# Start-up path of the attention block: packed weight loads, first-tile layernorm split over the Vector and GpSimd engines, and earlier release of the Q parts to scratch

A Trainium2 kernel in raw Bass, reviewed for correctness before it was run.

## The reference

~~~python
import numpy as np
import jax
import jax.numpy as jnp
def _softmax(x, axis=-1):
    return jax.nn.softmax(x, axis=axis)
def _gelu(x):
    return jax.nn.gelu(x, approximate=True)
def _silu(x):
    return jax.nn.silu(x)
def _sigmoid(x):
    return jax.nn.sigmoid(x)
def _layernorm(x, axis=-1, eps=1e-05):
    m = jnp.mean(x, axis=axis, keepdims=True)
    v = jnp.var(x, axis=axis, keepdims=True)
    return (x - m) / jnp.sqrt(v + eps)
def _scatter_add(tgt, idx, src, axis=0):
    return tgt.at[idx].add(src)
def _segment_sum(src, seg, n):
    return jax.ops.segment_sum(src, seg, n)
kernel_name = 'mk_sandwich_d1_jaxref_r8_6a41fa'
def setup_inputs(seed: int=0):
    np.random.seed(seed)
    _w = jnp.asarray
    def _L0_attn_setup():
        import jax, jax.numpy as jnp
        import numpy as np
        D_MODEL = 128
        NUM_HEADS = 16
        D_K = D_MODEL // NUM_HEADS
        key = jax.random.key(seed)
        ks = jax.random.split(key, 9)
        B, T = (2, 256)
        s = 1.0 / np.sqrt(D_MODEL)
        return {'x': jax.random.normal(ks[0], (B, T, D_MODEL), dtype=jnp.float32), 'w_q': jax.random.normal(ks[1], (D_MODEL, D_MODEL), dtype=jnp.float32) * s, 'b_q': jnp.zeros((D_MODEL,), dtype=jnp.float32), 'w_k': jax.random.normal(ks[2], (D_MODEL, D_MODEL), dtype=jnp.float32) * s, 'b_k': jnp.zeros((D_MODEL,), dtype=jnp.float32), 'w_v': jax.random.normal(ks[3], (D_MODEL, D_MODEL), dtype=jnp.float32) * s, 'b_v': jnp.zeros((D_MODEL,), dtype=jnp.float32), 'w_o': jax.random.normal(ks[4], (D_MODEL, D_MODEL), dtype=jnp.float32) * s, 'b_o': jnp.zeros((D_MODEL,), dtype=jnp.float32)}
    _L0_attn_in = _L0_attn_setup()
    def _L0_ffn_setup():
        import jax, jax.numpy as jnp
        import numpy as np
        HIDDEN = 128
        MOE_INTER = 64
        SHARED_INTER = 256
        N_EXPERTS = 32
        TOP_K = 6
        N_GROUP = 8
        TOPK_GROUP = 4
        ROUTED_SCALE = 2.5
        def _relu2(x):
            return jnp.square(jax.nn.relu(x))
        def _router(x, gate_w, e_bias):
            T = x.shape[0]
            logits = x.astype(jnp.float32) @ gate_w.astype(jnp.float32).T
            scores = jax.nn.sigmoid(logits)
            sc = scores + e_bias[None, :]
            g = sc.reshape(T, N_GROUP, N_EXPERTS // N_GROUP)
            group_scores = jax.lax.top_k(g, 2)[0].sum(-1)
            group_idx = jax.lax.top_k(group_scores, TOPK_GROUP)[1]
            group_mask = jnp.zeros_like(group_scores).at[jnp.arange(T)[:, None], group_idx].set(1.0)
            score_mask = jnp.repeat(group_mask, N_EXPERTS // N_GROUP, axis=1)
            masked = jnp.where(score_mask > 0, sc, 0.0)
            topk_idx = jax.lax.stop_gradient(jax.lax.top_k(masked, TOP_K)[1])
            topk_w = jnp.take_along_axis(scores, topk_idx, axis=1)
            topk_w = topk_w / (topk_w.sum(-1, keepdims=True) + 1e-20)
            topk_w = topk_w * ROUTED_SCALE
            return (topk_idx, topk_w)
        if __name__ == '__main__':
            out = reference(**setup_inputs())
            print(out.shape, out.dtype)
        key = jax.random.key(seed)
        ks = jax.random.split(key, 6)
        s = 0.02
        return {'hidden_states': jax.random.normal(ks[0], (2, 128, HIDDEN), jnp.float32), 'gate_w': jax.random.normal(ks[1], (N_EXPERTS, HIDDEN), jnp.float32) * s, 'e_bias': jnp.zeros((N_EXPERTS,), jnp.float32), 'up_w': jax.random.normal(ks[2], (N_EXPERTS, MOE_INTER, HIDDEN), jnp.float32) * s, 'down_w': jax.random.normal(ks[3], (N_EXPERTS, HIDDEN, MOE_INTER), jnp.float32) * s, 'shared_up_w': jax.random.normal(ks[4], (SHARED_INTER, HIDDEN), jnp.float32) * s, 'shared_down_w': jax.random.normal(ks[5], (HIDDEN, SHARED_INTER), jnp.float32) * s}
    _L0_ffn_in = _L0_ffn_setup()
    _d = {'L0_attn_x': _L0_attn_in['x'], 'L0_attn_w_q': _L0_attn_in['w_q'], 'L0_attn_b_q': _L0_attn_in['b_q'], 'L0_attn_w_k': _L0_attn_in['w_k'], 'L0_attn_b_k': _L0_attn_in['b_k'], 'L0_attn_w_v': _L0_attn_in['w_v'], 'L0_attn_b_v': _L0_attn_in['b_v'], 'L0_attn_w_o': _L0_attn_in['w_o'], 'L0_attn_b_o': _L0_attn_in['b_o'], 'L0_ffn_gate_w': _L0_ffn_in['gate_w'], 'L0_ffn_e_bias': _L0_ffn_in['e_bias'], 'L0_ffn_up_w': _L0_ffn_in['up_w'], 'L0_ffn_down_w': _L0_ffn_in['down_w'], 'L0_ffn_shared_up_w': _L0_ffn_in['shared_up_w'], 'L0_ffn_shared_down_w': _L0_ffn_in['shared_down_w']}
    _x0 = _d['L0_attn_x']
    _d['L0_attn_x'] = jax.random.normal(jax.random.fold_in(jax.random.key(seed), 1), (16, 256, 128), dtype=_x0.dtype)
    del _x0
    return _d
def reference(L0_attn_x, L0_attn_w_q, L0_attn_b_q, L0_attn_w_k, L0_attn_b_k, L0_attn_w_v, L0_attn_b_v, L0_attn_w_o, L0_attn_b_o, L0_ffn_gate_w, L0_ffn_e_bias, L0_ffn_up_w, L0_ffn_down_w, L0_ffn_shared_up_w, L0_ffn_shared_down_w):
    def _L0_attn_ref(x, w_q, b_q, w_k, b_k, w_v, b_v, w_o, b_o):
        import jax, jax.numpy as jnp
        import numpy as np
        D_MODEL = 128
        NUM_HEADS = 16
        D_K = D_MODEL // NUM_HEADS
        B, T, D = x.shape
        H, dk = (NUM_HEADS, D_K)
        def proj(w, b):
            y = jnp.einsum('btd,ed->bte', x, w) + b
            return y.reshape(B, T, H, dk).transpose(0, 2, 1, 3)
        q = proj(w_q, b_q)
        k = proj(w_k, b_k)
        v = proj(w_v, b_v)
        scores = jnp.einsum('bhtd,bhsd->bhts', q, k) / jnp.sqrt(jnp.float32(dk))
        attn = jax.nn.softmax(scores, axis=-1)
        out = jnp.einsum('bhts,bhsd->bhtd', attn, v)
        out = out.transpose(0, 2, 1, 3).reshape(B, T, D)
        return jnp.einsum('btd,ed->bte', out, w_o) + b_o
    def _L0_ffn_ref(hidden_states, gate_w, e_bias, up_w, down_w, shared_up_w, shared_down_w):
        import jax, jax.numpy as jnp
        import numpy as np
        HIDDEN = 128
        MOE_INTER = 64
        SHARED_INTER = 256
        N_EXPERTS = 32
        TOP_K = 6
        N_GROUP = 8
        TOPK_GROUP = 4
        ROUTED_SCALE = 2.5
        def _relu2(x):
            return jnp.square(jax.nn.relu(x))
        def _router(x, gate_w, e_bias):
            T = x.shape[0]
            logits = x.astype(jnp.float32) @ gate_w.astype(jnp.float32).T
            scores = jax.nn.sigmoid(logits)
            sc = scores + e_bias[None, :]
            g = sc.reshape(T, N_GROUP, N_EXPERTS // N_GROUP)
            group_scores = jax.lax.top_k(g, 2)[0].sum(-1)
            group_idx = jax.lax.top_k(group_scores, TOPK_GROUP)[1]
            group_mask = jnp.zeros_like(group_scores).at[jnp.arange(T)[:, None], group_idx].set(1.0)
            score_mask = jnp.repeat(group_mask, N_EXPERTS // N_GROUP, axis=1)
            masked = jnp.where(score_mask > 0, sc, 0.0)
            topk_idx = jax.lax.stop_gradient(jax.lax.top_k(masked, TOP_K)[1])
            topk_w = jnp.take_along_axis(scores, topk_idx, axis=1)
            topk_w = topk_w / (topk_w.sum(-1, keepdims=True) + 1e-20)
            topk_w = topk_w * ROUTED_SCALE
            return (topk_idx, topk_w)
        if __name__ == '__main__':
            out = reference(**setup_inputs())
            print(out.shape, out.dtype)
        B, S, H = hidden_states.shape
        x = hidden_states.reshape(-1, H)
        T = x.shape[0]
        topk_idx, topk_w = _router(x, gate_w, e_bias)
        combine = jnp.zeros((T, N_EXPERTS), topk_w.dtype).at[jnp.arange(T)[:, None], topk_idx].add(topk_w)
        h = _relu2(jnp.einsum('th,eih->tei', x, up_w))
        h = h * combine[:, :, None]
        moe_out = jnp.einsum('tei,ehi->th', h, down_w)
        shared = _relu2(x @ shared_up_w.T) @ shared_down_w.T
        return (moe_out + shared).reshape(B, S, H)
    x = L0_attn_x
    x = x + _layernorm(_L0_attn_ref(_layernorm(x, axis=-1), L0_attn_w_q, L0_attn_b_q, L0_attn_w_k, L0_attn_b_k, L0_attn_w_v, L0_attn_b_v, L0_attn_w_o, L0_attn_b_o), axis=-1)
    x = x + _layernorm(_L0_ffn_ref(_layernorm(x, axis=-1), L0_ffn_gate_w, L0_ffn_e_bias, L0_ffn_up_w, L0_ffn_down_w, L0_ffn_shared_up_w, L0_ffn_shared_down_w), axis=-1)
    return x
_drawn_inputs = setup_inputs
def setup_inputs(seed=0):
    import zlib
    import numpy as np
    out = dict(_drawn_inputs(seed))
    spreads = {'L0_attn_b_q': (0.0, 0.1),
     'L0_attn_b_k': (0.0, 0.1),
     'L0_attn_b_v': (0.0, 0.1),
     'L0_attn_b_o': (0.0, 0.1),
     'L0_ffn_e_bias': (0.0, 0.1)}
    factors = {}
    for name, (base, spread) in spreads.items():
        noise = np.random.default_rng([zlib.crc32(name.encode()), seed]).standard_normal(out[name].shape)
        drawn = base * np.exp(spread * noise) if base else spread * noise
        out[name] = jnp.asarray(drawn.astype(out[name].dtype))
    for name, factor in factors.items():
        out[name] = (out[name] * factor).astype(out[name].dtype)
    return out
~~~

## The kernel before

This version passed the check below.

Parts that the change does not touch are left out, as marked.

~~~python
from contextlib import ExitStack
import numpy as np
import concourse.bass as bass
from concourse import mybir
F32 = mybir.dt.float32
BF16 = mybir.dt.bfloat16
F32R = mybir.dt.float32r
I32 = mybir.dt.int32
ALU = mybir.AluOpType
ACT = mybir.ActivationFunctionType
AX = mybir.AxisListType
P = 128
NB, T, D = 16, 256, 128
H, DK = 16, 8
TH = T // P
NT = NB * TH
NBLK = H // 2
UB = NBLK // 2
NU = 2 * NB
SLOTS = 6
Q_PARTS = (0, 0, 0, 1, 1, 2)
K_PARTS = (0, 1, 2, 0, 1, 0)
QK_ROWS = SLOTS * DK
M_ROWS = 3
DIFF_ROWS = QK_ROWS + M_ROWS
HALF = P // 2
RING = 6
XSLOT = 2
LEAD = 3
S1_RING, S2_RING = 3, 2
SCALE = float(DK) ** -0.5
KEY_HEADS = (1, 0)
VC = 32
E, EI, GROUPS, TOPG, TOPK = 32, 64, 8, 4, 6
ROUTED_SCALE = 2.5
SI = 256
TILE = 512
NTILE = NB * T // TILE
C4 = TILE // P
RBLK = E * EI // P
SBLK = SI // P
FBLK = RBLK + SBLK
HRING = URING = 4
CGROUP, CRING = 2, 4
NGROUP = RBLK // CGROUP
ROOT_SCALE = ROUTED_SCALE ** 0.5
AHEAD = 4
FIRST = TH * AHEAD
ROUTE_AT = ((3, 4, 5, 6, 7, 8, 9, 11),
            (0, 1, 2, 3, 4, 5, 6, 8))
SPREAD_AT = (13, 11)
NORM_Y_AT = ((3, 4, 5, 6), (1, 3, 4, 5))
NORM_X1_AT = ((12, 13, 14, 15), (11, 12, 13, 14))
ROUTE_FIRST = {(NB - 3, 12): 0, (NB - 3, 14): 1, (NB - 2, 1): 2, (NB - 2, 4): 3, (NB - 2, 8): 4, (NB - 2, 9): 5,
               (NB - 2, 10): 6, (NB - 2, 12): 7}
PREP = (5, 8)
NORM_S = (1, 4, 7, 8)
LAG = 3
HIGH_MASK = -(1 << 12)
CUT = TILE // P
NCUT = -(-FBLK // CUT)
CUT_BATCH = 4
EPS = 1e-5
RSQRT_MAGIC = 0x5F3759DF
ONE_TWICE = float(np.array([0x3F803F80], np.uint32).view(np.float32)[0])
LN_LINKS = 5
RT_LINKS = 16
ABSENT, TAKEN = -3.0e38, 3.0e38
class Link:
    def __init__(self, eng, sem, base):
        self.eng, self.sem, self.base, self.n = eng, sem, base, 0
    def __call__(self, instruction):
        self.n += 1
        instruction.then_inc(self.sem, 1)
        self.eng.wait_ge(self.sem, self.base + self.n)
def block_kernel(nc, x, wq, wk, wv, wo, bq, bk, bv, bo, gate, ebias, up, shup, down, shdown,
                 ident_f, ident_b, out):
    with ExitStack() as ctx:
        def sb(name, shape, dt=F32):
            return ctx.enter_context(nc.sbuf_tensor(name, shape, dt))
        def ps(name, shape):
            return ctx.enter_context(nc.psum_tensor(name, shape, F32))
        def sem(name):
            return ctx.enter_context(nc.semaphore(name))
        q_scratch = nc.dram_tensor("q_scratch", (NB, SLOTS, 4, DK, UB, T), BF16).ap()
        k_scratch = nc.dram_tensor("k_scratch", (NB, SLOTS, 4, DK, UB, T), BF16).ap()
        c_scratch = nc.dram_tensor("c_scratch", (NTILE, NGROUP, 2, CGROUP, TILE), F32).ap()
        xbig = sb("xbig", [P, NT, D])
        ybig = sb("ybig", [P, NT, D])
        wq_sb, wk_sb = sb("wq_sb", [P, D]), sb("wk_sb", [P, D])
        wv_sb, wo_sb = sb("wv_sb", [P, D]), sb("wo_sb", [P, D])
        bqk_sb = sb("bqk_sb", [P, 2])
        bv_sb, bo_sb = sb("bv_sb", [P, D]), sb("bo_sb", [P, D])
        gate_sb = sb("gate_sb", [P, E])
        ebias_sb = sb("ebias_sb", [P, C4, E])
        up_hi, up_lo = sb("up_hi", [P, FBLK, P], F32R), sb("up_lo", [P, FBLK, P], F32R)
        down_sb = sb("down_sb", [P, FBLK, D])
        idf, idb = sb("idf", [P, P]), sb("idb", [P, P], BF16)
        stats, stats2, stats3, stats4 = (sb(n, [P, c, 6]) for n, c in (
            ("stats", NT), ("stats2", C4), ("stats3", C4), ("stats4", C4)))
        rs1, nm1 = sb("rs1", [P, NT]), sb("nm1", [P, NT])
        rs2, nm2 = sb("rs2", [P, C4]), sb("nm2", [P, C4])
        rs3, nm3 = sb("rs3", [P, C4]), sb("nm3", [P, C4])
        rs4, nm4 = sb("rs4", [P, C4]), sb("nm4", [P, C4])
        nw_v, nw_t, nw_m, nw_d, nw_h = (sb(f"nw_{n}", [P, NT]) for n in "vtmdh")
        work2, work3, work4 = ([sb(f"work{k}_{n}", [P, C4]) for n in "vtmdh"] for k in (2, 3, 4))
        tiny = sb("tiny", [P, 2])
        power = sb("power", [P, NT])
        xn = sb("xn", [P, TH, D])
        xnT = [sb(f"xnT{i}", [P, T]) for i in range(3)]
        q_parts = [sb(f"q_parts{i}", [P, 3, T], BF16) for i in range(2)]
        k_parts = [sb(f"k_parts{i}", [P, 3, T], BF16) for i in range(2)]
        q_rest, k_rest = sb("q_rest", [P, T]), sb("k_rest", [P, T])
        qp = [sb(f"qp{i}", [P, UB, T], BF16) for i in range(RING)]
        kp = [sb(f"kp{i}", [P, UB, T], BF16) for i in range(RING)]
# ... lines 116 to 135 left out
        G_ALL, E_ALL = GROUPS + 8 - TOPG, E + 8 - TOPK
# ... lines 137 to 156 left out
        pX, pY = ps("pX", [P, TILE]), ps("pY", [P, TILE])
        pXb = pX[:, :].bitcast(BF16)
        pU = [pS1[i][:, :] for i in range(2)] + [pS2[i][:, :, :].rearrange("p a b -> p (a b)") for i in range(2)]
        pF = [pS1[2][:, :], pY[:, :]]
        pN = pO[:, :, :].rearrange("p a b -> p (a b)")
        xq_loaded = [sem(f"xq_loaded{i}") for i in range(3)]
        wqk_loaded = sem("wqk_loaded")
        wa_loaded = sem("wa_loaded")
        wb_loaded = sem("wb_loaded")
        tiny_set = sem("tiny_set")
        preset = sem("preset")
        ones_set = sem("ones_set")
        ln1_done = sem("ln1_done")
        ln1_stats = sem("ln1_stats")
        ln1_rest_done = sem("ln1_rest_done")
        ln1_rest_link = sem("ln1_rest_link")
        ln1_link = sem("ln1_link")
        xn_done = sem("xn_done")
        xnT_done = sem("xnT_done")
        xnT_kept = sem("xnT_kept")
        qk_done = sem("qk_done")
        part1_done = sem("part1_done")
        rest_done = sem("rest_done")
        part2_done = sem("part2_done")
        part3_done = sem("part3_done")
        scratch_done = [sem(f"scratch_done{i}") for i in range(2)]
        packed = [sem(f"packed{i}") for i in range(RING)]
# ... lines 184 to 230 left out
        rect_done = sem("rect_done")
        sq_done = sem("sq_done")
        down_done = sem("down_done")
        fT_kept = sem("fT_kept")
        f_done = sem("f_done")
        ln4_done = sem("ln4_done")
        fn_done = sem("fn_done")
        var4_done, root4_done = sem("var4_done"), sem("root4_done")
        ln4_last = sem("ln4_last")
        ot_done = sem("ot_done")
        ot_last = sem("ot_last")
        stored = [sem(f"stored{i}") for i in range(2)]
        N_WQK, N_WA, N_WB = 5, 5, 9
        N_PARTS = 16 * 6
        Y_ALL = NB
        block = ctx.enter_context(nc.Block())
        def x1_bank(i):
            return pX[:, :] if i < 2 else pF[(i - 1) % 2]
        def part3(eng, wait, b):
            wait(part2_done, b + 1)
            eng.tensor_tensor(q_parts[b % 2][:, 2], q_rest[:, :], q_parts[b % 2][:, 1], ALU.subtract)
            eng.tensor_tensor(k_parts[b % 2][:, 2], k_rest[:, :], k_parts[b % 2][:, 1],
                              ALU.subtract).then_inc(part3_done, 1)
        def norm_chain(eng, wait, link, st, work, rs, nm, before_write=None, fused=False):
            v, t, m, d, half = work
            even, odd = st[:, :, 0:3], st[:, :, 3:6]
            eng.tensor_tensor(d, even[:, :, 1], odd[:, :, 1], ALU.subtract)
            eng.tensor_tensor(m, even[:, :, 1], odd[:, :, 1], ALU.add)
            link(eng.tensor_tensor(v, even[:, :, 2], odd[:, :, 2], ALU.add))
            eng.tensor_tensor(d, d, d, ALU.mult)
            eng.tensor_scalar(m, m, -0.5, None, ALU.mult)
            link(eng.tensor_scalar(v, v, 1.0 / D, EPS, ALU.mult, ALU.add))
            link(eng.tensor_scalar(d, d, 0.25, None, ALU.mult))
            link(eng.tensor_tensor(v, v, d, ALU.add))
            if before_write:
                wait(*before_write)
            if not fused:
                link(eng.tensor_tensor(rs, v, power[:, 0:v.shape[-1]], ALU.pow))
                return eng.tensor_tensor(nm, m, rs, ALU.mult)
            eng.tensor_scalar(half, v, -0.5, None, ALU.mult)
            link(eng.tensor_scalar(rs.bitcast(I32), v.bitcast(I32), -0.5, float(RSQRT_MAGIC), ALU.mult, ALU.add))
            for _ in range(3):
                link(eng.tensor_tensor(t, rs, rs, ALU.mult))
                link(eng.tensor_tensor(t, t, half, ALU.mult))
                link(eng.scalar_tensor_tensor(out=rs, in0=t, scalar=1.5, in1=rs, op0=ALU.add, op1=ALU.mult))
            return eng.tensor_tensor(nm, m, rs, ALU.mult)
        @block.sync
        def _(sp):
            xd = x.rearrange("(n p) d -> p n d", p=P)
            sp.dma_start(xbig[:, 0:TH], xd[:, 0:TH]).then_inc(xq_loaded[0], 16)
            sp.dma_start(idf[:, :], ident_f).then_inc(wqk_loaded, 16)
            sp.dma_start(wq_sb[:, :], wq).then_inc(wqk_loaded, 16)
            sp.dma_start(wk_sb[:, :], wk).then_inc(wqk_loaded, 16)
            sp.dma_start(bqk_sb[:, 0:1], bq.unsqueeze(1)).then_inc(wqk_loaded, 16)
            sp.dma_start(bqk_sb[:, 1:2], bk.unsqueeze(1)).then_inc(wqk_loaded, 16)
            sp.dma_start(xbig[:, TH:FIRST], xd[:, TH:FIRST]).then_inc(xq_loaded[1], 16)
            sp.dma_start(wv_sb[:, :], wv).then_inc(wa_loaded, 16)
            sp.dma_start(bv_sb[:, :], bv.unsqueeze(0).to_broadcast((P, D))).then_inc(wa_loaded, 16)
            sp.dma_start(idb[:, :], ident_b).then_inc(wa_loaded, 16)
            sp.dma_start(wo_sb[:, :], wo).then_inc(wa_loaded, 16)
            sp.dma_start(bo_sb[:, :], bo.unsqueeze(0).to_broadcast((P, D))).then_inc(wa_loaded, 16)
            sp.dma_start(xbig[:, FIRST:NT], xd[:, FIRST:NT]).then_inc(xq_loaded[2], 16)
            def write_parts(b):
                sp.wait_ge(part3_done, b + 1)
                for parts, which, scratch in ((q_parts[b % 2], Q_PARTS, q_scratch), (k_parts[b % 2], K_PARTS, k_scratch)):
                    s = 0
                    while s < SLOTS:
                        n = 1
                        step = which[s + 1] - which[s] if s + 1 < SLOTS else 0
                        while s + n < SLOTS and step in (0, 1) and which[s + n] - which[s + n - 1] == step:
                            n += 1
                        dst = scratch[b, s:s + n].rearrange("s u d j t -> (u d j) s t")
                        src = (parts[:, which[s]:which[s] + n, :] if n > 1 and step
                               else parts[:, which[s]:which[s] + 1, :].to_broadcast((P, n, T)))
                        sp.dma_start(dst, src).then_inc(scratch_done[b % 2], 16)
                        s += n
            def load_unit(u):
# ... lines 308 to 311 left out
                for hh in range(2):
                    rows = slice(HALF * hh, HALF * hh + QK_ROWS)
                    for dst, scratch in ((qp[u % RING][rows], q_scratch), (kp[u % RING][rows], k_scratch)):
                        sp.dma_start(dst, scratch[b, :, 2 * half + hh].rearrange("s d j t -> s d (j t)")
                                     ).then_inc(packed[u % RING], 16)
            def load_max(u):
# ... lines 318 to 356 left out
            def load_c(i, g):
# ... lines 358 to 363 left out
                sp.dma_start(c_ring[n % CRING][:, :, :],
                             c_scratch[i, g].rearrange("r k t -> r (k t)").unsqueeze(0).to_broadcast((EI, 2, CGROUP * TILE))
                             ).then_inc(c_loaded[n % CRING], 16)
            def store(i):
# ... lines 368 to 374 left out
                        store(i - 2)
            store(NTILE - 2)
            for half in range(2):
                sp.wait_ge(ot_last, half + 1)
                c = C4 // 2 * half
                sp.dma_start(od[:, NT - C4 + c:NT - C4 // 2 + c], ot[(NTILE - 1) % 2][:, c:c + C4 // 2]
                             ).then_inc(stored[(NTILE - 1) % 2], 16)
            sp.wait_ge(stored[0], 16 * (NTILE // 2))
            sp.wait_ge(stored[1], 16 * (NTILE // 2 + 1))
        @block.gpsimd
        def _(pool):
            nc.gpsimd.memset(tiny[:, 0:1], 0.0).then_inc(tiny_set, 1)
            for i in range(RING):
                ins = nc.gpsimd.memset(kp[i][:, :, :].rearrange("p a b -> p (a b)").bitcast(F32), ONE_TWICE)
            ins.then_inc(ones_set, 1)
            nc.gpsimd.memset(m_zero[:, :, :, :], 0.0)
            nc.gpsimd.memset(power[:, :], -0.5)
            for tile, n in ((g_score, GROUPS), (g_best, TOPG), (masked, E), (e_best, TOPK)):
                nc.gpsimd.memset(tile[:, :, n:], ABSENT)
            for i in range(2):
                nc.gpsimd.memset(vv[i][:, :, :, DK + 1:VC], 0.0)
                ins = nc.gpsimd.memset(vv[i][:, :, :, DK:DK + 1], 1.0)
            ins.then_inc(preset, 1)
            def split_max(u):
                pool.wait_ge(max_done, 2 * UB * (u + 1))
                if u >= 1:
                    pool.wait_ge(mT_done, u)
                link = Link(pool, mparts_link, 3 * u)
                m, zero = mneg[u % 2], m_zero[:, :, :, :]
                link(nc.gpsimd.tensor_tensor(m_parts[:, :, :, 0], m[:, :, :, :], zero, ALU.add))
                link(nc.gpsimd.tensor_tensor(m_rest[:, :, :, :], m[:, :, :, :], m_parts[:, :, :, 0], ALU.subtract))
                link(nc.gpsimd.tensor_tensor(m_parts[:, :, :, 1], m_rest[:, :, :, :], zero, ALU.add))
                nc.gpsimd.tensor_tensor(m_parts[:, :, :, 2], m_rest[:, :, :, :], m_parts[:, :, :, 1],
                                        ALU.subtract).then_inc(mparts_done, 1)
            def norm(i, link_sem, stats_sem, st, work, rs, nm, used, ready):
                link = Link(pool, link_sem, LN_LINKS * i)
                pool.wait_ge(stats_sem, i + 1)
                norm_chain(nc.gpsimd, pool.wait_ge, link, st[:, :, :],
                           [w[:, :] for w in work], rs[:, :], nm[:, :],
                           (used, i) if i >= 1 else None).then_inc(ready, 1)
                assert link.n == LN_LINKS
            def part2(b):
                pool.wait_ge(rest_done, b + 1)
                nc.gpsimd.tensor_copy(q_parts[b % 2][:, 1], q_rest[:, :])
                nc.gpsimd.tensor_copy(k_parts[b % 2][:, 1], k_rest[:, :]).then_inc(part2_done, 1)
            def norm_x(b):
                pool.wait_ge(ln1_rest_done, 2)
                pool.wait_ge(xnT_done, b)
                for th in range(TH):
                    t = TH * b + th
                    ins = nc.gpsimd.tensor_scalar(xn[:, th], xbig[:, t], rs1[:, t:t + 1], nm1[:, t:t + 1],
                                                  ALU.mult, ALU.add)
                ins.then_inc(xn_done, 1)
            def chain_y(i):
                norm(i, ln2_link, y_stats, stats2, work2, rs2, nm2, yn_done, ln2_done)
# ... lines 430 to 433 left out
            def root_of_sum(i):
                pool.wait_ge(wsum_done, i + 1)
                nc.gpsimd.tensor_tensor(w_root[:, :], w_sum[:, :], power[:, 0:C4], ALU.pow).then_inc(wroot_done, 1)
            def residual1(i):
                pool.wait_ge(yn_done, i + 1)
                xi = xbig[:, C4 * i:C4 * (i + 1)]
                nc.gpsimd.tensor_tensor(xi, xi, yn[:, :, :], ALU.add).then_inc(x1_done, 1)
            def residual2(i):
                pool.wait_ge(fn_done, i + 1)
                if i >= 2:
                    pool.wait_ge(stored[i % 2], 16 * (i // 2))
                nc.gpsimd.tensor_tensor(ot[i % 2][:, :, :], xbig[:, C4 * i:C4 * (i + 1)], fn[:, :, :],
                                        ALU.add).then_inc(ot_done, 1)
            def chain_x(n, t0, t1):
                pool.wait_ge(ln1_stats, n + 1)
                norm_chain(nc.gpsimd, pool.wait_ge, Link(pool, ln1_rest_link, LN_LINKS * n), stats[:, t0:t1],
                           [w[:, t0:t1] for w in (nw_v, nw_t, nw_m, nw_d, nw_h)],
                           rs1[:, t0:t1], nm1[:, t0:t1]).then_inc(ln1_rest_done, 1)
            chain_x(0, TH, FIRST)
            for u in range(NU):
                split_max(u)
                if u == 0:
                    part3(nc.gpsimd, pool.wait_ge, 2)
                    chain_x(1, FIRST, NT)
                if u % 2 == 0 and u >= 2:
                    if u // 2 + 2 < NB:
                        part2(u // 2 + 2)
                        part3(nc.gpsimd, pool.wait_ge, u // 2 + 2)
                    if u // 2 + 3 < NB:
                        norm_x(u // 2 + 3)
# ... lines 464 to 472 left out
            for i in range(NTILE):
# ... lines 474 to 482 left out
                    chain_y(i + 3)
                if i >= 1:
                    residual2(i - 1)
            pool.wait_ge(var4_done, 1)
            nc.gpsimd.tensor_tensor(rs4[:, :], work4[0][:, :], power[:, 0:C4], ALU.pow).then_inc(root4_done, 1)
        @block.scalar
        def _(act):
            def normalise(out_, in_, rs, nm):
                return nc.scalar.activation(out_, in_, ACT.Identity, bias=nm, scale=rs)
            def copy(out_, in_):
                return nc.scalar.activation(out_, in_, ACT.Copy)
            def norm_x(b):
                act.wait_ge(*((ln1_done, 1) if b == 0 else (ln1_rest_done, 1 if TH * b < FIRST else 2)))
                if b >= 1:
                    act.wait_ge(xnT_done, b)
                for th in range(TH):
                    t = TH * b + th
                    ins = normalise(xn[:, th], xbig[:, t], rs1[:, t:t + 1], nm1[:, t:t + 1])
                ins.then_inc(xn_done, 1)
            def keep_xnT(b):
                act.wait_ge(xnT_done, b + 1)
                if b >= 3:
                    act.wait_ge(v_done, b - 2)
                copy(xnT[b % 3][:, :], pX[:, 0:T]).then_inc(xnT_kept, 1)
            def part1_q(b):
                act.wait_ge(qk_done, b + 1)
                if b >= 2:
                    act.wait_ge(scratch_done[b % 2], N_PARTS * (b // 2))
                nc.scalar.activation(q_parts[b % 2][:, 0], pX[:, 0:T], ACT.Identity, bias=bqk_sb[:, 0:1])
            def part1_k(b):
                nc.scalar.activation(k_parts[b % 2][:, 0], pX[:, T:2 * T], ACT.Identity,
                                     bias=bqk_sb[:, 1:2]).then_inc(part1_done, 1)
            def part1(b):
                part1_q(b)
                part1_k(b)
            def part2(b):
                assert b < AHEAD
                act.wait_ge(rest_done, b + 1)
                copy(q_parts[b % 2][:, 1], q_rest[:, :])
                copy(k_parts[b % 2][:, 1], k_rest[:, :]).then_inc(part2_done, 1)
            def keep_mT(u):
                act.wait_ge(mT_done, u + 1)
# ... lines 525 to 601 left out
                copy(fT_sb[:, :], pF[i % 2]).then_inc(fT_kept, 1)
            def norm_f(i, c):
                if c == 0:
                    act.wait_ge(ln4_done, i + 1)
                    if i >= 1:
                        act.wait_ge(ot_done, i)
                ins = normalise(fn[:, c], pN[:, D * c:D * (c + 1)], rs4[:, c:c + 1], nm4[:, c:c + 1])
                if c == C4 - 1:
                    ins.then_inc(fn_done, 1)
            act.wait_ge(tiny_set, 1)
            nc.scalar.activation(tiny[:, 1:2], tiny[:, 0:1], ACT.Exp)
            act.wait_ge(wqk_loaded, 16 * N_WQK)
            act.wait_ge(xq_loaded[0], 16)
            for b in range(AHEAD):
                if b == 1:
                    act.wait_ge(xq_loaded[1], 16)
                if b == AHEAD - 1:
                    keep_mT(0)
                norm_x(b)
                keep_xnT(b)
                part1(b)
                if b + 1 < AHEAD:
                    part2(b)
            keep_mT(1)
            act.wait_ge(xq_loaded[2], 16)
            for b in range(NB):
                proj = b + AHEAD < NB
                last = b == NB - 1
                for s in range(H):
                    exp(b, s)
                    if s == 3 and b >= 1:
# ... lines 633 to 690 left out
                            keep_xT(i + 2)
                    if i >= 1:
                        if k == 2:
                            keep_fT(i - 1)
                        if 14 <= k < 14 + C4:
                            norm_f(i - 1, k - 14)
            keep_fT(NTILE - 1)
        @block.vector
        def _(dve):
            def rest(b):
                dve.wait_ge(part1_done, b + 1)
                if b >= 1:
                    dve.wait_ge(part3_done, b)
                for i, (left, parts) in enumerate(((q_rest, q_parts[b % 2]), (k_rest, k_parts[b % 2]))):
                    ins = nc.vector.scalar_tensor_tensor(out=left[:, :], in0=pX[:, T * i:T * (i + 1)],
                                                         scalar=bqk_sb[:, i:i + 1], in1=parts[:, 0],
                                                         op0=ALU.add, op1=ALU.subtract)
                ins.then_inc(rest_done, 1)
            def keep_v(b):
                dve.wait_ge(v_done, b + 1)
                if b >= 2:
                    dve.wait_ge(pv_done, 4 * (b - 1))
                nc.vector.tensor_tensor(vv[b % 2][:, :, :, 0:DK],
                                        pY[:, 0:T].rearrange("p (a h d) -> p a h d", a=TH, h=H),
                                        bv_sb[:, :].rearrange("p (h d) -> p h d", h=H).unsqueeze(1)
                                        .to_broadcast((P, TH, H, DK)),
                                        ALU.add).then_inc(v_kept, 1)
            def row_max(u, k, hh):
                if k == 0 and hh == 0 and u >= 2:
# ... lines 720 to 722 left out
                nc.vector.tensor_reduce(mneg[u % 2][:, :, hh, k], pS1[n % S1_RING][:, :].rearrange("p (a s) -> p a s", a=TH),
                                        AX.X, ALU.max, negate=True).then_inc(max_done, 1)
            def norm_o(b, th):
                dve.wait_ge(o_done, TH * b + th + 1)
# ... lines 727 to 731 left out
                nc.vector.tensor_tensor(o_sb[:, th].rearrange("p (h d) -> p h d", h=H), o[:, :, 0:DK],
                                        o_rec[:, th].unsqueeze(2).to_broadcast((P, H, DK)),
                                        ALU.mult).then_inc(o_kept, 1)
            def keep_y(b):
                dve.wait_ge(y_done, b + 1)
                nc.vector.tensor_tensor(ybig[:, TH * b:TH * (b + 1)],
                                        pY[:, 0:T].rearrange("p (a e) -> p a e", a=TH),
                                        bo_sb[:, :].unsqueeze(1).to_broadcast((P, TH, D)),
                                        ALU.add).then_inc(y_kept, 1)
            def stats_y(i):
                dve.wait_ge(y_kept, 2 * (i + 1))
# ... lines 743 to 769 left out
            def route(link, i, step):
# ... lines 771 to 804 left out
                if step == 6:
                    link(nc.vector.tensor_reduce(w_sum[:, :], comb[:, :, :], AX.X, ALU.add))
                    nc.vector.tensor_scalar(w_sum[:, :], w_sum[:, :], 1e-20, None, ALU.add).then_inc(wsum_done, 1)
                if step == 7:
                    dve.wait_ge(wroot_done, i + 1)
                    nc.vector.scalar_tensor_tensor(out=root_c[:, :, :], in0=root_c[:, :, :], scalar=ROOT_SCALE,
                                                   in1=w_root[:, :].unsqueeze(2).to_broadcast((P, C4, E)),
                                                   op0=ALU.mult, op1=ALU.mult).then_inc(c_done, 1)
                    assert link.n == RT_LINKS, link.n
            def cut_x(i):
# ... lines 815 to 823 left out
                if i >= 2:
                    dve.wait_ge(up_done, FBLK * (i - 1))
                nc.vector.tensor_tensor(x_lo[i % 2], xT[:, :], x_cut[:, :], ALU.subtract).then_inc(xlo_done, 1)
            def cut_up(c):
                if c == 0:
                    dve.wait_ge(wb_loaded, 16 * N_WB)
                else:
                    dve.wait_ge(whi_done, c)
# ... lines 832 to 837 left out
                nc.vector.tensor_tensor(up_lo[:, blocks].rearrange("p a b -> p (a b)"), up_in[c], bits,
                                        ALU.subtract).then_inc(wlo_done, 1)
            def rect(i, k):
                n = FBLK * i + k
# ... lines 842 to 846 left out
                if k < SBLK:
                    nc.vector.tensor_scalar(r_sb[n % URING][:, :], pU[n % URING], 0.0, None,
                                            ALU.max).then_inc(rect_done, 1)
                    return
                group, at = divmod(RBLK * i + k - SBLK, CGROUP)
                if at == 0:
                    dve.wait_ge(c_loaded[group % CRING], 16 * (group // CRING + 1))
                nc.vector.scalar_tensor_tensor(out=r_sb[n % URING][:, :], in0=pU[n % URING], scalar=0.0,
                                               in1=c_ring[group % CRING][:, at], op0=ALU.max,
                                               op1=ALU.mult).then_inc(rect_done, 1)
            link = Link(dve, ln1_link, 0)
            dve.wait_ge(xq_loaded[0], 16)
            for t in range(TH):
                ins = nc.vector.bn_stats(stats[:, t, :], xbig[:, t])
            link(ins)
            norm_chain(nc.vector, dve.wait_ge, link, stats[:, 0:TH],
                       [w[:, 0:TH] for w in (nw_v, nw_t, nw_m, nw_d, nw_h)],
                       rs1[:, 0:TH], nm1[:, 0:TH], fused=True).then_inc(ln1_done, 1)
            dve.wait_ge(xq_loaded[1], 16)
            for t in range(TH, FIRST):
                ins = nc.vector.bn_stats(stats[:, t, :], xbig[:, t])
            ins.then_inc(ln1_stats, 1)
            dve.wait_ge(wqk_loaded, 16 * N_WQK)
            rest(0)
            part3(nc.vector, dve.wait_ge, 0)
            dve.wait_ge(wa_loaded, 16 * N_WA)
            dve.wait_ge(preset, 1)
            keep_v(0)
            dve.wait_ge(xq_loaded[2], 16)
            for t in range(FIRST, FIRST + NT // 3):
                nc.vector.bn_stats(stats[:, t, :], xbig[:, t])
            rest(1)
            part3(nc.vector, dve.wait_ge, 1)
            for t in range(FIRST + NT // 3, NT):
                ins = nc.vector.bn_stats(stats[:, t, :], xbig[:, t])
            ins.then_inc(ln1_stats, 1)
            rest(2)
# ... lines 884 to 945 left out
            link(nc.vector.scalar_tensor_tensor(out=d, in0=d, scalar=0.25, in1=d, op0=ALU.mult, op1=ALU.mult))
            nc.vector.tensor_tensor(v, v, d, ALU.add).then_inc(var4_done, 1)
            dve.wait_ge(fn_done, NTILE - 1)
            dve.wait_ge(ot_done, NTILE - 1)
# ... lines 950 to 960 left out
        def _(pe):
            mm, tr = nc.tensor.matmul, nc.tensor.transpose
            def transpose_x(b):
                pe.wait_ge(xn_done, b + 1)
                for th in range(TH):
                    ins = tr(pX[:, P * th:P * (th + 1)], xn[:, th], idf[:, :])
                ins.then_inc(xnT_done, 1)
            def project_q(b):
                pe.wait_ge(xnT_kept, b + 1)
                mm(pX[:, 0:T], wq_sb[:, :], xnT[b % 3][:, :], start=True, stop=True)
            def project_k(b):
                mm(pX[:, T:2 * T], wk_sb[:, :], xnT[b % 3][:, :], start=True, stop=True).then_inc(qk_done, 1)
            def project_v(b):
                pe.wait_ge(xnT_kept, b + 1)
# ... lines 975 to 1072 left out
            def up_block(i, k):
# ... lines 1074 to 1085 left out
                mm(bank, up_hi[:, block], x_lo[i % 2], start=False, stop=False)
                mm(bank, up_lo[:, block], x_hi[i % 2], start=False, stop=True).then_inc(up_done, 1)
            def down_block(n):
                i, k = divmod(n, FBLK)
# ... lines 1090 to 1099 left out
            def transpose_f(i):
# ... lines 1101 to 1105 left out
                ins.then_inc(f_done, 1)
            pe.wait_ge(wqk_loaded, 16 * N_WQK)
            def project(b):
                if b >= 1:
# ... lines 1110 to 1113 left out
            for b in range(AHEAD - 1):
                project(b)
                if b == 0:
                    pe.wait_ge(wa_loaded, 16 * N_WA)
                    project_v(0)
            for u in range(LEAD):
# ... lines 1120 to 1130 left out
            for b in range(NB):
                proj = b + AHEAD < NB
                last = b == NB - 1
                for j in range(NBLK):
# ... lines 1135 to 1157 left out
                    if j == 3:
                        if b >= 1:
                            pe.wait_ge(*((y_kept, b - 1) if last else (v_kept, b + 2)))
                            transpose_o(b - 1, 0)
                        if not last:
# ... lines 1163 to 1167 left out
                        elif b == NB - 3:
                            pe.wait_ge(wb_loaded, 16 * N_WB)
                            logits(0)
                    if j == 4:
# ... lines 1172 to 1185 left out
                    if j == 6:
# ... lines 1187 to 1189 left out
                        if 2 * b + 3 < NU:
                            pe.wait_ge(*((o_kept, TH * b) if b >= 1 else (xnT_kept, AHEAD + 1)))
                            transpose_max(2 * b + 3)
                    if j == 7:
# ... lines 1194 to 1203 left out
            for i in range(NTILE):
                for k in range(FBLK):
# ... lines 1206 to 1226 left out
                    if i + 1 < NTILE:
                        if i == 0 and k == 1:
                            pe.wait_ge(o_kept, TH * (NB - 1))
                            transpose_x1(1)
                        if k == (2 if i == 0 else 0):
                            logits(i + 1)
                        if k == SPREAD_AT[i >= 1]:
                            transpose_c(i + 1)
                        if k == 17 - (i >= 1) and i + 2 < NTILE:
                            pe.wait_ge(*((fT_kept, i) if i >= 1 else (y_kept, NB)))
                            transpose_x1(i + 2)
            for n in range(FBLK * NTILE - LAG, FBLK * NTILE):
                down_block(n)
            transpose_f(NTILE - 1)
def kernel(**inputs):
    import ml_dtypes
    import concourse.bacc as bacc
    from concourse.bass_utils import run_bass_kernel_spmd
    a = {k: np.asarray(v) for k, v in inputs.items()}
    order = lambda w: w.reshape((2, UB, 2, DK) + w.shape[1:]).transpose(
        (0, 2, 3, 1) + tuple(range(4, 3 + w.ndim))).reshape(w.shape)
    names = ["x", "wq", "wk", "wv", "wo", "bq", "bk", "bv", "bo", "gate", "ebias", "up", "shup", "down", "shdown",
             "ident_f", "ident_b"]
    arrays = {
        "x": a["L0_attn_x"].reshape(NB * T, D),
        "wq": order(a["L0_attn_w_q"]).T,
        "wk": order(a["L0_attn_w_k"]).T,
        "wv": a["L0_attn_w_v"].T,
        "wo": a["L0_attn_w_o"].T,
        "bq": order(a["L0_attn_b_q"]),
        "bk": order(a["L0_attn_b_k"]),
        "bv": a["L0_attn_b_v"],
        "bo": a["L0_attn_b_o"],
        "gate": a["L0_ffn_gate_w"].T,
        "ebias": a["L0_ffn_e_bias"],
        "up": a["L0_ffn_up_w"].reshape(NGROUP, 2, CGROUP, EI, D).transpose(4, 0, 2, 3, 1).reshape(D, RBLK, P),
        "shup": a["L0_ffn_shared_up_w"].reshape(SI // P, P, D).transpose(2, 0, 1),
        "down": a["L0_ffn_down_w"].reshape(NGROUP, 2, CGROUP, D, EI).transpose(4, 1, 0, 2, 3).reshape(P, RBLK, D),
        "shdown": a["L0_ffn_shared_down_w"].reshape(D, SI // P, P).transpose(2, 1, 0),
        "ident_f": np.eye(P, dtype=np.float32),
        "ident_b": np.eye(P, dtype=ml_dtypes.bfloat16),
    }
    nc = bacc.Bacc("TRN2", target_bir_lowering=False, num_devices=1)
    args, maps = [], {}
    for name in names:
        v = np.ascontiguousarray(arrays[name])
        maps[f"in_{name}"] = v
        args.append(nc.dram_tensor(f"in_{name}", v.shape, mybir.dt.from_np(v.dtype), kind="ExternalInput").ap())
    args.append(nc.dram_tensor("out_x", (NB * T, D), F32, kind="ExternalOutput").ap())
    block_kernel(nc, *args)
    r = run_bass_kernel_spmd(nc, [maps], core_ids=[0])
    return r.results[0]["out_x"].reshape(NB, T, D)
~~~

## The change

The change shortens the time before the first matmul. The identity, wq, wk and both projection biases arrive in one transfer, and wv, wo and their broadcast biases in another. The first two LayerNorm tiles drop the long Newton chain: the Vector engine forms the variance, GpSimd raises it to the power -0.5 while the Vector engine centres x, and the Vector engine then scales `xn` itself. `part3` now signals after the Q half as well as after the K half, so the Q scratch writes can begin while the K half is still being computed.

~~~diff
--- before.py
+++ after.py
@@ -72,10 +72,10 @@
     def __call__(self, instruction):
         self.n += 1
         instruction.then_inc(self.sem, 1)
         self.eng.wait_ge(self.sem, self.base + self.n)
-def block_kernel(nc, x, wq, wk, wv, wo, bq, bk, bv, bo, gate, ebias, up, shup, down, shdown,
-                 ident_f, ident_b, out):
+def block_kernel(nc, x, wqk, wvo, gate, ebias, up, shup, down, shdown,
+                 ident_b, out):
     with ExitStack() as ctx:
         def sb(name, shape, dt=F32):
             return ctx.enter_context(nc.sbuf_tensor(name, shape, dt))
         def ps(name, shape):
@@ -86,17 +86,17 @@
         k_scratch = nc.dram_tensor("k_scratch", (NB, SLOTS, 4, DK, UB, T), BF16).ap()
         c_scratch = nc.dram_tensor("c_scratch", (NTILE, NGROUP, 2, CGROUP, TILE), F32).ap()
         xbig = sb("xbig", [P, NT, D])
         ybig = sb("ybig", [P, NT, D])
-        wq_sb, wk_sb = sb("wq_sb", [P, D]), sb("wk_sb", [P, D])
-        wv_sb, wo_sb = sb("wv_sb", [P, D]), sb("wo_sb", [P, D])
-        bqk_sb = sb("bqk_sb", [P, 2])
-        bv_sb, bo_sb = sb("bv_sb", [P, D]), sb("bo_sb", [P, D])
+        wqk_sb, wvo_sb = sb("wqk_sb", [P, 3 * D + 2]), sb("wvo_sb", [P, 4 * D])
+        idf, wq_sb, wk_sb = (wqk_sb[:, D * i:D * (i + 1)] for i in range(3))
+        bqk_sb = wqk_sb[:, 3 * D:3 * D + 2]
+        wv_sb, wo_sb, bv_sb, bo_sb = (wvo_sb[:, D * i:D * (i + 1)] for i in range(4))
         gate_sb = sb("gate_sb", [P, E])
         ebias_sb = sb("ebias_sb", [P, C4, E])
         up_hi, up_lo = sb("up_hi", [P, FBLK, P], F32R), sb("up_lo", [P, FBLK, P], F32R)
         down_sb = sb("down_sb", [P, FBLK, D])
-        idf, idb = sb("idf", [P, P]), sb("idb", [P, P], BF16)
+        idb = sb("idb", [P, P], BF16)
         stats, stats2, stats3, stats4 = (sb(n, [P, c, 6]) for n, c in (
             ("stats", NT), ("stats2", C4), ("stats3", C4), ("stats4", C4)))
         rs1, nm1 = sb("rs1", [P, NT]), sb("nm1", [P, NT])
         rs2, nm2 = sb("rs2", [P, C4]), sb("nm2", [P, C4])
@@ -165,9 +165,9 @@
         wb_loaded = sem("wb_loaded")
         tiny_set = sem("tiny_set")
         preset = sem("preset")
         ones_set = sem("ones_set")
-        ln1_done = sem("ln1_done")
+        var1_done, root1_done = sem("var1_done"), sem("root1_done")
         ln1_stats = sem("ln1_stats")
         ln1_rest_done = sem("ln1_rest_done")
         ln1_rest_link = sem("ln1_rest_link")
         ln1_link = sem("ln1_link")
@@ -239,17 +239,18 @@
         ln4_last = sem("ln4_last")
         ot_done = sem("ot_done")
         ot_last = sem("ot_last")
         stored = [sem(f"stored{i}") for i in range(2)]
-        N_WQK, N_WA, N_WB = 5, 5, 9
+        N_WQK, N_WA, N_WB = 1, 2, 9
         N_PARTS = 16 * 6
         Y_ALL = NB
         block = ctx.enter_context(nc.Block())
         def x1_bank(i):
             return pX[:, :] if i < 2 else pF[(i - 1) % 2]
         def part3(eng, wait, b):
             wait(part2_done, b + 1)
-            eng.tensor_tensor(q_parts[b % 2][:, 2], q_rest[:, :], q_parts[b % 2][:, 1], ALU.subtract)
+            eng.tensor_tensor(q_parts[b % 2][:, 2], q_rest[:, :], q_parts[b % 2][:, 1],
+                              ALU.subtract).then_inc(part3_done, 1)
             eng.tensor_tensor(k_parts[b % 2][:, 2], k_rest[:, :], k_parts[b % 2][:, 1],
                               ALU.subtract).then_inc(part3_done, 1)
         def norm_chain(eng, wait, link, st, work, rs, nm, before_write=None, fused=False):
             v, t, m, d, half = work
@@ -277,23 +278,17 @@
         @block.sync
         def _(sp):
             xd = x.rearrange("(n p) d -> p n d", p=P)
             sp.dma_start(xbig[:, 0:TH], xd[:, 0:TH]).then_inc(xq_loaded[0], 16)
-            sp.dma_start(idf[:, :], ident_f).then_inc(wqk_loaded, 16)
-            sp.dma_start(wq_sb[:, :], wq).then_inc(wqk_loaded, 16)
-            sp.dma_start(wk_sb[:, :], wk).then_inc(wqk_loaded, 16)
-            sp.dma_start(bqk_sb[:, 0:1], bq.unsqueeze(1)).then_inc(wqk_loaded, 16)
-            sp.dma_start(bqk_sb[:, 1:2], bk.unsqueeze(1)).then_inc(wqk_loaded, 16)
+            sp.dma_start(wqk_sb[:, :], wqk).then_inc(wqk_loaded, 16)
             sp.dma_start(xbig[:, TH:FIRST], xd[:, TH:FIRST]).then_inc(xq_loaded[1], 16)
-            sp.dma_start(wv_sb[:, :], wv).then_inc(wa_loaded, 16)
-            sp.dma_start(bv_sb[:, :], bv.unsqueeze(0).to_broadcast((P, D))).then_inc(wa_loaded, 16)
+            sp.dma_start(wvo_sb[:, :], wvo).then_inc(wa_loaded, 16)
             sp.dma_start(idb[:, :], ident_b).then_inc(wa_loaded, 16)
-            sp.dma_start(wo_sb[:, :], wo).then_inc(wa_loaded, 16)
-            sp.dma_start(bo_sb[:, :], bo.unsqueeze(0).to_broadcast((P, D))).then_inc(wa_loaded, 16)
             sp.dma_start(xbig[:, FIRST:NT], xd[:, FIRST:NT]).then_inc(xq_loaded[2], 16)
             def write_parts(b):
-                sp.wait_ge(part3_done, b + 1)
-                for parts, which, scratch in ((q_parts[b % 2], Q_PARTS, q_scratch), (k_parts[b % 2], K_PARTS, k_scratch)):
+                for i, (parts, which, scratch) in enumerate(((q_parts[b % 2], Q_PARTS, q_scratch),
+                                                             (k_parts[b % 2], K_PARTS, k_scratch))):
+                    sp.wait_ge(part3_done, 2 * b + i + 1)
                     s = 0
                     while s < SLOTS:
                         n = 1
                         step = which[s + 1] - which[s] if s + 1 < SLOTS else 0
@@ -383,13 +378,15 @@
             sp.wait_ge(stored[1], 16 * (NTILE // 2 + 1))
         @block.gpsimd
         def _(pool):
             nc.gpsimd.memset(tiny[:, 0:1], 0.0).then_inc(tiny_set, 1)
+            nc.gpsimd.memset(power[:, :], -0.5)
             for i in range(RING):
                 ins = nc.gpsimd.memset(kp[i][:, :, :].rearrange("p a b -> p (a b)").bitcast(F32), ONE_TWICE)
             ins.then_inc(ones_set, 1)
             nc.gpsimd.memset(m_zero[:, :, :, :], 0.0)
-            nc.gpsimd.memset(power[:, :], -0.5)
+            pool.wait_ge(var1_done, 1)
+            nc.gpsimd.tensor_tensor(rs1[:, 0:TH], nw_v[:, 0:TH], power[:, 0:TH], ALU.pow).then_inc(root1_done, 1)
             for tile, n in ((g_score, GROUPS), (g_best, TOPG), (masked, E), (e_best, TOPK)):
                 nc.gpsimd.memset(tile[:, :, n:], ABSENT)
             for i in range(2):
                 nc.gpsimd.memset(vv[i][:, :, :, DK + 1:VC], 0.0)
@@ -491,11 +488,10 @@
                 return nc.scalar.activation(out_, in_, ACT.Identity, bias=nm, scale=rs)
             def copy(out_, in_):
                 return nc.scalar.activation(out_, in_, ACT.Copy)
             def norm_x(b):
-                act.wait_ge(*((ln1_done, 1) if b == 0 else (ln1_rest_done, 1 if TH * b < FIRST else 2)))
-                if b >= 1:
-                    act.wait_ge(xnT_done, b)
+                act.wait_ge(ln1_rest_done, 1 if TH * b < FIRST else 2)
+                act.wait_ge(xnT_done, b)
                 for th in range(TH):
                     t = TH * b + th
                     ins = normalise(xn[:, th], xbig[:, t], rs1[:, t:t + 1], nm1[:, t:t + 1])
                 ins.then_inc(xn_done, 1)
@@ -610,15 +606,15 @@
                     ins.then_inc(fn_done, 1)
             act.wait_ge(tiny_set, 1)
             nc.scalar.activation(tiny[:, 1:2], tiny[:, 0:1], ACT.Exp)
             act.wait_ge(wqk_loaded, 16 * N_WQK)
-            act.wait_ge(xq_loaded[0], 16)
             for b in range(AHEAD):
                 if b == 1:
                     act.wait_ge(xq_loaded[1], 16)
                 if b == AHEAD - 1:
                     keep_mT(0)
-                norm_x(b)
+                if b >= 1:
+                    norm_x(b)
                 keep_xnT(b)
                 part1(b)
                 if b + 1 < AHEAD:
                     part2(b)
@@ -699,9 +695,9 @@
         def _(dve):
             def rest(b):
                 dve.wait_ge(part1_done, b + 1)
                 if b >= 1:
-                    dve.wait_ge(part3_done, b)
+                    dve.wait_ge(part3_done, 2 * b)
                 for i, (left, parts) in enumerate(((q_rest, q_parts[b % 2]), (k_rest, k_parts[b % 2]))):
                     ins = nc.vector.scalar_tensor_tensor(out=left[:, :], in0=pX[:, T * i:T * (i + 1)],
                                                          scalar=bqk_sb[:, i:i + 1], in1=parts[:, 0],
                                                          op0=ALU.add, op1=ALU.subtract)
@@ -858,11 +854,22 @@
             dve.wait_ge(xq_loaded[0], 16)
             for t in range(TH):
                 ins = nc.vector.bn_stats(stats[:, t, :], xbig[:, t])
             link(ins)
-            norm_chain(nc.vector, dve.wait_ge, link, stats[:, 0:TH],
-                       [w[:, 0:TH] for w in (nw_v, nw_t, nw_m, nw_d, nw_h)],
-                       rs1[:, 0:TH], nm1[:, 0:TH], fused=True).then_inc(ln1_done, 1)
+            even, odd = stats[:, 0:TH, 0:3], stats[:, 0:TH, 3:6]
+            d, m, v = (w[:, 0:TH] for w in (nw_d, nw_m, nw_v))
+            nc.vector.tensor_tensor(d, even[:, :, 1], odd[:, :, 1], ALU.subtract)
+            nc.vector.tensor_tensor(m, even[:, :, 1], odd[:, :, 1], ALU.add)
+            link(nc.vector.tensor_tensor(v, even[:, :, 2], odd[:, :, 2], ALU.add))
+            nc.vector.tensor_scalar(v, v, 1.0 / D, EPS, ALU.mult, ALU.add)
+            link(nc.vector.scalar_tensor_tensor(out=d, in0=d, scalar=0.25, in1=d, op0=ALU.mult, op1=ALU.mult))
+            nc.vector.tensor_tensor(v, v, d, ALU.add).then_inc(var1_done, 1)
+            link(nc.vector.scalar_tensor_tensor(out=xn[:, :, :], in0=m.unsqueeze(2).to_broadcast((P, TH, D)), scalar=-0.5,
+                                                in1=xbig[:, 0:TH], op0=ALU.mult, op1=ALU.add))
+            dve.wait_ge(root1_done, 1)
+            for th in range(TH):
+                ins = nc.vector.tensor_scalar(xn[:, th], xn[:, th], rs1[:, th:th + 1], None, ALU.mult)
+            ins.then_inc(xn_done, 1)
             dve.wait_ge(xq_loaded[1], 16)
             for t in range(TH, FIRST):
                 ins = nc.vector.bn_stats(stats[:, t, :], xbig[:, t])
             ins.then_inc(ln1_stats, 1)
@@ -1244,27 +1251,22 @@
     from concourse.bass_utils import run_bass_kernel_spmd
     a = {k: np.asarray(v) for k, v in inputs.items()}
     order = lambda w: w.reshape((2, UB, 2, DK) + w.shape[1:]).transpose(
         (0, 2, 3, 1) + tuple(range(4, 3 + w.ndim))).reshape(w.shape)
-    names = ["x", "wq", "wk", "wv", "wo", "bq", "bk", "bv", "bo", "gate", "ebias", "up", "shup", "down", "shdown",
-             "ident_f", "ident_b"]
+    names = ["x", "wqk", "wvo", "gate", "ebias", "up", "shup", "down", "shdown",
+             "ident_b"]
     arrays = {
         "x": a["L0_attn_x"].reshape(NB * T, D),
-        "wq": order(a["L0_attn_w_q"]).T,
-        "wk": order(a["L0_attn_w_k"]).T,
-        "wv": a["L0_attn_w_v"].T,
-        "wo": a["L0_attn_w_o"].T,
-        "bq": order(a["L0_attn_b_q"]),
-        "bk": order(a["L0_attn_b_k"]),
-        "bv": a["L0_attn_b_v"],
-        "bo": a["L0_attn_b_o"],
+        "wqk": np.concatenate([np.eye(P, dtype=np.float32), order(a["L0_attn_w_q"]).T, order(a["L0_attn_w_k"]).T,
+                               order(a["L0_attn_b_q"])[:, None], order(a["L0_attn_b_k"])[:, None]], axis=1),
+        "wvo": np.concatenate([a["L0_attn_w_v"].T, a["L0_attn_w_o"].T, np.broadcast_to(a["L0_attn_b_v"], (P, D)),
+                               np.broadcast_to(a["L0_attn_b_o"], (P, D))], axis=1),
         "gate": a["L0_ffn_gate_w"].T,
         "ebias": a["L0_ffn_e_bias"],
         "up": a["L0_ffn_up_w"].reshape(NGROUP, 2, CGROUP, EI, D).transpose(4, 0, 2, 3, 1).reshape(D, RBLK, P),
         "shup": a["L0_ffn_shared_up_w"].reshape(SI // P, P, D).transpose(2, 0, 1),
         "down": a["L0_ffn_down_w"].reshape(NGROUP, 2, CGROUP, D, EI).transpose(4, 1, 0, 2, 3).reshape(P, RBLK, D),
         "shdown": a["L0_ffn_shared_down_w"].reshape(D, SI // P, P).transpose(2, 1, 0),
-        "ident_f": np.eye(P, dtype=np.float32),
         "ident_b": np.eye(P, dtype=ml_dtypes.bfloat16),
     }
     nc = bacc.Bacc("TRN2", target_bir_lowering=False, num_devices=1)
     args, maps = [], {}
~~~

## The check

The check is the build for the chip, then a run in the instruction-level simulator with its race detector on. The run must end, and the outputs must be finite and agree with the reference within bounds. The ways it can end:

A. it passes
B. a data race: two accesses to the same memory (SBUF, PSUM or DRAM) that nothing orders, a PSUM bank conflict among them
C. a semaphore race: a wait that different increments can meet, or an increment or clear that is not ordered with a wait and can change what the wait sees
D. deadlock or hang: instructions wait on each other for ever, whether the build finds the cycle, the simulator stops, or the run times out
E. NaN or inf turns up in an output or on the way
F. wrong values: finite, but they differ from the reference by more than the check allows
G. a read of memory that was never written or still holds another tile's data, or an access out of bounds
H. the build refuses the kernel: no space, an operand or instruction that the hardware rules do not allow, or a check of the builder such as low-precision accumulation
I. the chip stops the program with an error

## The review, before the run

**Same-engine order on GpSimd (least trusted).**
- `nc.gpsimd.memset(power[:, :], -0.5)` now runs second in the Pool stream. Six `kp` memsets and the `m_zero` memset follow it.
- Next come `pool.wait_ge(var1_done, 1)` and `tensor_tensor(rs1[:, 0:TH], nw_v[:, 0:TH], power[:, 0:TH], ALU.pow)`.
- The wait orders `nw_v`, which the Vector engine writes. It says nothing about `power`: up to `var1_done` the Vector engine waits only on `xq_loaded[0]` and its own `ln1_link`, so no Pool completion reaches that increment.
- Pool waits on none of its own semaphores before the pow. `ones_set` is incremented after the `power` memset, but Pool never waits for it.
- In the old version the first reader of `power` was the pow in `chain_x(0)`, behind four `link` waits on Pool's own completions. Those covered the memset.
- The rest of the kernel waits for every visible same-engine read-after-write on Pool. `split_max` links three times, `part3` on Pool waits for Pool's own `part2_done`, and `norm_x` on Pool waits for `ln1_rest_done`. `norm_chain` places a link between `d*d` and `d*0.25` although two other instructions lie between them.
- On silicon the distance and the per-core order probably make this harmless. The Trainium skill's GPSIMD Engine Reference describes stale reads only across different cores' partitions, and here each core reads its own. A detector that takes order only from semaphores sees an unordered write and read of `power`.

**First-tile LayerNorm on the Vector engine.** `ln1_link` counts 1 (stats), 2 (`v`), 3 (`d`), 4 (`xn` centred).
- `d` and `m` complete before link 2. The scaled `v` completes before link 3, so `v + d` is ordered.
- The in-place scale of `xn` follows link 4 and `root1_done`.
- The arithmetic holds: `v/D + EPS + 0.25*d*d` is the variance plus eps, and `m*-0.5 + x` is x minus the mean.
- `nm1[:, 0:TH]` is no longer written, and no shown code reads it.

**`xn_done`.** The Vector engine gives count 1, ACT gives 2 to 4, and Pool gives the rest. ACT's `norm_x(1)` waits for `xnT_done` 1, which PE raises after `xn_done` 1. Both the increments and the overwrite of `xn` are therefore ordered.

**`part3_done`.** There are two increments per batch.
- `write_parts(b)` waits 2b+1 for Q and 2b+2 for K. `rest(b)` waits 2b, that is, both halves of b-1.
- The hand-over from Vector (counts 1 to 4) to Pool (from 5) is ordered by `rest(2)` waiting for 4, then `rest_done`, `part2_done` and Pool's `part3(2)`.
- Q's transfer reads only `q_parts`, while the K subtract writes only `k_parts`. Six transfers per batch still match `N_PARTS`.

**Loads.** `wqk_loaded` gets one transfer (16) and `N_WQK = 1`. `wa_loaded` gets `wvo` and `idb` (32) and `N_WA = 2`.
- `wqk` is 128 × 386: identity, wq, wk, then two bias columns. These match the slices `D*i` and `3*D:3*D+2`.
- `wvo` is 128 × 512 in the order wv, wo, bv, bo, which matches.
- The slices start at partition 0 with 4-byte alignment. Slicing an access pattern again already occurs, as in `even[:, :, 1]`.
- `names` and the signature agree in order.

**Removed ACT wait.** ACT no longer waits for `xq_loaded[0]`. Its first read of `xbig` is tile 2, after `xq_loaded[1]`.

**Deadlock.** Pool waits for Vector's `var1_done`, which needs only x. Vector then waits for `root1_done`, which needs only Pool's memsets. There is no cycle. SP's two waits per batch follow production order.

**Memory and numerics.** The SBUF total is unchanged, and PSUM use does not change. Pow on Pool already serves the other tiles. The only value differences are rounding in two tiles.

Everything else closes on a line of code. The `power` memset has no ordering line, so the forecast rests on whether the detector accepts program order on GpSimd.

A 0.36, B 0.52, C 0.03, D 0.02, E 0.01, F 0.02, G 0.01, H 0.02, I 0.01

Forecast: B.

## The result

The version failed with a data race.

~~~text
RaceCondition: Single-core race (core 0)
READ(power) without proper synchronization with prior op WRITE(power) which is Pool instruction #6, but this READ is only synchronized with Pool instructions through #4.
Prior Instruction I-649 :  PL Memset out=[dt.float32@power_set:[[32, 128], [1, 32]]] mode=Const constant=3204448256 
Current Instruction I-658 :  PL TensorTensor wait:S[var1_done]>=1 out=[dt.float32@rs1_set:[[32, 128], [1, 2]]] in=[dt.float32@nw_v_set:[[32, 128], [1, 2]], dt.float32@power_set:[[32, 128], [1, 2]]] op=AluOpType.pow  update:S[root1_done]++1
~~~

## The repair

A later version passed the same check. Against the failing version:

~~~diff
--- before.py
+++ after.py
@@ -378,18 +378,19 @@
             sp.wait_ge(stored[1], 16 * (NTILE // 2 + 1))
         @block.gpsimd
         def _(pool):
             nc.gpsimd.memset(tiny[:, 0:1], 0.0).then_inc(tiny_set, 1)
             nc.gpsimd.memset(power[:, :], -0.5)
             for i in range(RING):
                 ins = nc.gpsimd.memset(kp[i][:, :, :].rearrange("p a b -> p (a b)").bitcast(F32), ONE_TWICE)
             ins.then_inc(ones_set, 1)
             nc.gpsimd.memset(m_zero[:, :, :, :], 0.0)
+            pool.wait_ge(ones_set, 1)
             pool.wait_ge(var1_done, 1)
             nc.gpsimd.tensor_tensor(rs1[:, 0:TH], nw_v[:, 0:TH], power[:, 0:TH], ALU.pow).then_inc(root1_done, 1)
             for tile, n in ((g_score, GROUPS), (g_best, TOPG), (masked, E), (e_best, TOPK)):
                 nc.gpsimd.memset(tile[:, :, n:], ABSENT)
             for i in range(2):
                 nc.gpsimd.memset(vv[i][:, :, :, DK + 1:VC], 0.0)
                 ins = nc.gpsimd.memset(vv[i][:, :, :, DK:DK + 1], 1.0)
             ins.then_inc(preset, 1)
             def split_max(u):
~~~

## Why

**The fault.** The change adds a read of `power` to the Pool stream, ahead of the link waits that used to stand before every read of it. The lines are `nc.gpsimd.memset(power[:, :], -0.5)`, followed later by

`pool.wait_ge(var1_done, 1)`
`nc.gpsimd.tensor_tensor(rs1[:, 0:TH], nw_v[:, 0:TH], power[:, 0:TH], ALU.pow).then_inc(root1_done, 1)`

Between them stand six `kp` memsets and the `m_zero` memset. None is followed by a Pool wait on a Pool completion. The only wait in front of the pow is `var1_done`.

`var1_done` is raised by the Vector engine, which up to that point waits on `xq_loaded[0]` (a load) and on its own `ln1_link`. No Pool completion reaches that increment, so the wait orders `nw_v` and not `power`.

**How the message arises.** The write named is I-649, a Memset with constant 3204448256. That is 0xBF000000, the bits of -0.5, so it is the `power` memset. The read named is I-658, the pow that carries `wait:S[var1_done]>=1`. The gap of nine fits six `kp` memsets, one `m_zero` memset, the wait and the pow.

The tool calls the write Pool instruction #6 and says the read is ordered only through #4. If the `tiny` memset is #5, the pow has seen the completion of no memset in this block. What #1 to #4 are is not shown.

**Why the version before passed.** Vector's first-tile chain was `fused=True`, which does not use `power`. The first Pool read of `power` was in `chain_x(0, TH, FIRST)`. There four `link(...)` calls precede the pow, each waiting on a Pool instruction issued after the memset.

**The repair.** The one effective line is `pool.wait_ge(ones_set, 1)`. `ones_set` is raised by the last `kp` memset, which comes after the `power` memset in the Pool stream. Pool thus waits for its own completion past #6, and the run with this line passed.

The wait works because the change had already moved the `power` memset in front of the `kp` loop. In its old place, after `m_zero`, it would follow the instruction that raises `ones_set`, and that wait would not cover it (not run). The `m_zero` memset is still outside the wait, but the pow does not read it. The failing version and the repair differ in nothing else, so the packed loads, the `part3_done` counts and Vector's own chain had no part in the fault.

This is a real ordering and not merely a way round the checker. The Trainium skill's GPSIMD Engine Reference says that an instruction completes when all eight cores have finished and its writes have landed. It also says that each core takes its share of the next instruction only after its share of the one before. An increment on the memset itself with a wait on it should serve as well (not run).

**Not settled.** No run shows whether the pow would ever have read wrong bytes. The run failed with the race report, and no output of the failing version is shown.

## On a chip

Probably only the checker objects, but no chip run is shown. The Trainium skill's GPSIMD Engine Reference reports stale reads when a core reads partitions that a different core wrote in the preceding Pool instruction; here, from the code, each core reads its own partitions and seven memsets lie between. The page does not promise that the same-core case is safe without a wait.

## The review in hindsight

The review was right and named the pair the tool named. The deciding step was to ask what the new wait actually orders: "The wait orders `nw_v`, which the Vector engine writes. It says nothing about `power`". It then traced Vector's own waits back to a load and to its own link, and found that Pool waits on none of its own semaphores before the pow.

It also explained why the old version passed, through the four links in `chain_x(0)`. It noticed that "`ones_set` is incremented after the `power` memset, but Pool never waits for it", which is the wait the repair adds.

It kept 0.36 on a pass because it was unsure whether the detector accepts program order on GpSimd. Its own list of Pool waits on Pool completions, such as the three links in `split_max`, already pointed to the answer. The places it closed as safe agree with the repaired run, which passed with all of them unchanged.

## What to carry to other kernels

When an instruction is moved or added ahead of a chain of same-engine waits, list every operand it reads and find a wait that covers each writer, constants set by a memset included. A wait on another engine's semaphore covers an earlier write of one's own engine only if the increment it waits for is itself ordered after the completion of that write. The race detector did not take Pool program order alone as ordering a write before a later read, even with seven instructions between. A semaphore already raised by a later compute instruction (not a DMA) of the same engine can supply the missing wait, as `ones_set` did here.
